# A change to a kernel

A Trainium2 kernel in Tile. Each change is traced through the code before it is run; then its result is given, and at the end why.

## The inputs

From the reference program:

~~~python
kernel_name = 'mk_xattn_ffn_d2_seqx_r4_45d20b'
~~~

The reference program's inputs, by name, type and shape:

~~~text
x: float32 [8, 512, 256]
ctx_512: float32 [8, 512, 128]
L0_xattn_Wk: float32 [256, 256]
L0_xattn_bk: float32 [256]
L0_xattn_Wq: float32 [256, 256]
L0_xattn_bq: float32 [256]
L0_xattn_Wv: float32 [256, 256]
L0_xattn_bv: float32 [256]
L0_xattn_Wck: float32 [128, 256]
L0_xattn_bck: float32 [256]
L0_xattn_Wcq: float32 [256, 256]
L0_xattn_bcq: float32 [256]
L0_xattn_Wcv: float32 [128, 256]
L0_xattn_bcv: float32 [256]
L0_xattn_Wp: float32 [256, 256]
L0_xattn_bp: float32 [256]
L0_ffn_w1: float32 [1024, 256]
L0_ffn_b1: float32 [1024]
L0_ffn_w2: float32 [256, 1024]
L0_ffn_b2: float32 [256]
L1_xattn_Wq: float32 [256, 256]
L1_xattn_bq: float32 [256]
L1_xattn_Wk: float32 [128, 256]
L1_xattn_bk: float32 [256]
L1_xattn_Wv: float32 [128, 256]
L1_xattn_bv: float32 [256]
L1_xattn_Wo: float32 [256, 256]
L1_xattn_bo: float32 [256]
L1_ffn_w1: float32 [1024, 256]
L1_ffn_b1: float32 [1024]
L1_ffn_w2: float32 [256, 1024]
L1_ffn_b2: float32 [256]
~~~

## The kernel

This version passes the check below. Parts that the changes do not touch are left out, as marked.

~~~python
import heapq
from contextlib import ExitStack
import concourse.bass as bass
from concourse import mybir
from concourse.masks import make_identity
F32 = mybir.dt.float32
F32R = mybir.dt.float32r
BF16 = mybir.dt.bfloat16
SYNC = mybir.DependencyInfo(mybir.DependencyClass.Sync, mybir.DependencyReason.DATA)
AF = mybir.ActivationFunctionType
ALU = mybir.AluOpType
AX = mybir.AxisListType
DRAM = bass.MemoryType.DRAM
NB, T, C, CC, H, D, FF = 8, 512, 256, 128, 16, 16, 1024
P = 128
NT = T // P
MAGIC = 12582912.0
NEG = -1e30
LN_EPS = 1e-5
VST = 20
NQK = 3
LEAD = 4.0
NEARLY = 5
TURNED = 3
FT = 2
BUFS = {
    "p": 14, "xa": 1, "xlt": 2, "cxt": 2, "qkt": 2, "ev": 2, "oc": 2, "rb": 1, "ys": 2, "yt": 1, "xb": 2,
    "fy": 1, "h": 1, "hq": 1, "hqt": 1, "xr": 1, "xqt": 2, "mx": 2, "vt": 2,
}
UNITS = (
    [(k, b) for b in range(6) for k in "SC"]
    + [("X", 0)]
    + [u for b in range(6, 8) for u in (("S", b), ("C", b), ("X", b - 5))]
    + [("X", b) for b in range(3, 8)]
)
NU = len(UNITS)
NG = 4 * NU
MAXS = {"X": [(p, (qt,)) for qt in range(NT) for p in (1, 0)]}
MAXS["S"] = [(p, qts) for qts in ((0, 2), (1,), (3,)) for p in (1, 0)]
EXPS = {"X": [(p, (kt,)) for kt in range(NT) for p in (0, 1)]}
EXPS["S"] = [(p, kts) for kts in ((0,), (1, 3), (2,)) for p in (0, 1)]
AVS = {"X": [(0,), (1,), (2,), (3,)], "S": [(0,), (1,), (2,), (3,)]}
for of in (MAXS, EXPS, AVS):
    of["C"] = of["X"]
MAX_STEPS, EXP_STEPS, AV_STEPS = (
    [(G, i) for G in range(NG) for i in range(len(of[UNITS[G // 4][0]]))] for of in (MAXS, EXPS, AVS)
)
CAPS = {"sm": 2, "st": 2, "av": 2, "gn": 3}
LAT = 0.06
PE_OUT = 0.2
SWITCH = 0.095
RATE = {
    "act": (0.171, 1 / 1202), "dve": (0.16, 1 / 962), "dve2": (0.16, 1 / 1500),
    "pool": (0.19, 1 / 1200), "pool2": (0.184, 1 / 471),
}
OVERLAP = {"act": 0.1, "dve": 0.085, "pool": 0.035}
class Plan:
    def __init__(self):
        self.clock = dict.fromkeys(("pe", "act", "dve", "pool", "sp", "dma"), 0.0)
        self.at = {}
        self.jobs = []
        self.rings = {tag: [0.0] * n for tag, n in BUFS.items()}
        self.free = dict.fromkeys(range(8), 0.0)
        self.caps = dict(CAPS)
        self.held = {use: [] for use in CAPS}
        self.turn = 0.0
        self.mode = "full"
    @property
    def now(self):
        return self.clock["pe"]
    def run(self, eng, us, *deps):
        t = max(self.clock[eng], self.now, *(d + LAT for d in deps)) + us
        self.clock[eng] = t - OVERLAP.get(eng, 0.0)
        return t
    def pe(self, cols, mode="full"):
        if mode != self.mode:
            self.clock["pe"] += SWITCH
            self.mode = mode
        self.clock["pe"] += 0.008 + cols / 2340
        return self.clock["pe"] + PE_OUT - LAT
    def would(self, kind, n, *deps):
        fixed, rate = RATE[kind]
        return max(self.clock[kind], self.now, *(d + LAT for d in deps)) + fixed + n * rate
    def op(self, kind, n, *deps):
        fixed, rate = RATE[kind]
        return self.run(kind.rstrip("2"), fixed + n * rate, *deps)
    def dma(self, kb, *deps, dims=2, rate=195):
        t = self.run("sp", 0.33 if dims == 2 else 0.65, *deps)
        self.clock["dma"] = max(self.clock["dma"], t + 0.95) + kb / rate
        return self.clock["dma"] + 0.35
    def until(self, *keys):
        while not all(k in self.at for k in keys):
            yield self.now + 0.2
        t = max((self.at[k] for k in keys), default=0.0)
        if t + LAT > self.now:
            yield t + LAT
        return t
    def take(self, tag):
        ring = self.rings[tag]
        while not ring:
            yield self.now + 0.2
        t = heapq.heappop(ring)
        if t + LAT > self.now:
            yield t + LAT
        return t
    def give(self, tag, t):
        heapq.heappush(self.rings[tag], t)
    def _best(self, use, n=1):
        if not self.caps[use]:
            return None
        now = self.now
        free = {i: max(t, now) for i, t in self.free.items()}
        if use == "sm":
            can = [(max(t, free[i + 1]), i) for i, t in free.items() if i % 2 == 0 and i + 1 in free]
            if not can:
                return None
            t, i = min(can)
            got = [i, i + 1]
        else:
            can = sorted((t, free.get(i ^ 1, 1e9) <= now, i) for i, t in free.items())
            if len(can) < n:
                return None
            got = [i for _, _, i in can[:n]]
            t = can[n - 1][0]
        held = self.held[use] = sorted(x for x in self.held[use] if x > now)
        k = len(held) - self.caps[use]
        if t <= now:
            t = max(self.free[i] for i in got)
        return max(t, held[k] if k >= 0 else 0.0), got
    def bank_at(self, use, n=1):
        best = self._best(use, n)
        return best and best[0]
    def bank_take(self, use, n=1):
        got = self._best(use, n)[1]
        self.caps[use] -= 1
        for i in got:
            del self.free[i]
        return got[0] if n == 1 else got
    def bank_give(self, use, i, t, last=True):
        if last:
            self.caps[use] += 1
            self.held[use].append(t)
        self.free[i] = t
        if use == "sm":
            self.free[i + 1] = t
    def start(self, job, prio=1):
        self.jobs.append([self.now, 0.0, prio, job])
    def run_jobs(self, before=None):
        while True:
            ready = [
                j for j in self.jobs if j[0] <= self.now and (not j[1] or before is None or j[0] < before)
            ]
            if not ready:
                return False
            j = min(ready, key=lambda j: (j[1] > 0, j[2], j[0]))
            was = self.now
            r = next(j[3], None)
            if r is None:
                self.jobs.remove(j)
            elif isinstance(r, tuple):
                j[0], j[1] = r[0], r[1]
            else:
                j[0], j[1] = r, 0.0
            if self.now > was:
                return True
FEED = {"rows": 2.2, "cols": 1.4, "full": 1.4}
PATIENCE = {"rows": 0.0, "cols": 3.0, "full": -3.0}
GQ, AHEAD = 4, 3
H1, H2 = {}, {}
DVE_HANDICAP = 0.3
class Readers:
    def __init__(self, eng, of, last):
        self.eng, self.of, self.last = eng, of, last
    def __getattr__(self, name):
        f = getattr(self.eng, name)
        def call(*args, **kw):
            r = f(*args, **kw)
            for a in (*args, *kw.values()):
                for i in self.of.get(a.tensor.name, ()) if isinstance(a, bass.AP) else ():
                    self.last[i][1].append(r.ins)
            return r
        return call
class Writer(Readers):
    def __init__(self, tc, *args):
        super().__init__(tc.nc.tensor, *args)
        self.tc = tc
    def matmul(self, out, *args, **kw):
        r = self.eng.matmul(out, *args, **kw)
        name = out.tensor.name
        for i in self.of[name]:
            if self.last[i][0] != name:
                for reader in self.last[i][1]:
                    self.tc.add_manual_dep(r.ins, reader.name, SYNC, reason="bank")
                self.last[i] = (name, [])
        return r
class Engines:
    def __init__(self, tc):
        nc = tc.nc
        with ExitStack() as guards:
            self.banks = [guards.enter_context(nc.psum_tensor(f"bank{i}", (P, T), F32)).ap() for i in range(8)]
        self.pairs = [
            nc.alloc_psum_tensor(f"pair{i}", (P, 2 * T), F32).ap().rearrange("p (a b) -> p a b", a=2) for i in range(4)
        ]
        of = {f"bank{i}": (i,) for i in range(8)}
        of.update({f"pair{i}": (2 * i, 2 * i + 1) for i in range(4)})
        last = [("", []) for _ in range(8)]
        self.tensor = Writer(tc, of, last)
        self.vector, self.scalar = (Readers(e, of, last) for e in (nc.vector, nc.scalar))
        self.gpsimd, self.sync = nc.gpsimd, nc.sync
def build(tc, A, out):
    nc = Engines(tc)
    ctx = ExitStack()
    ctx.enter_context(tc.manual_schedule())
    const = ctx.enter_context(tc.tile_pool(name="const", bufs=1))
    dram = ctx.enter_context(tc.tile_pool(name="dram", bufs=1, space=DRAM))
    work_stack, ffn_stack = ExitStack(), ExitStack()
    wp = work_stack.enter_context(tc.tile_pool(name="work", bufs=1))
    ffp = ffn_stack.enter_context(tc.tile_pool(name="ffn0", bufs=1, side="right"))
    plan = Plan()
    at, take, give, until = plan.at, plan.take, plan.give, plan.until
    op, dma = plan.op, plan.dma
    def tile(tag, shape, dtype, name, pool=wp):
        return pool.tile(shape, dtype, tag=tag, name=name, bufs=BUFS[tag])
    pairs, banks = nc.pairs, nc.banks
    def gen_bank():
        while (t := plan.bank_at("gn")) is None:
            yield plan.now + 0.2
        i = plan.bank_take("gn")
        if t + LAT > plan.now:
            yield pe_next(t)
        return banks[i], i
    def give_bank(i, t):
        plan.bank_give("gn", i, t)
    def pe_next(t=None):
        return (plan.now if t is None else t + LAT, 1.0)
    with tc.tile_pool(name="start", bufs=1) as start:
        ident_f = start.tile([P, P], F32, name="ident_f")
        make_identity(tc.nc, ident_f)
        ident_r = const.tile([P, P], F32R, name="ident_r")
        nc.vector.tensor_copy(ident_r, ident_f)
    ident = ident_r.bitcast(F32)
    mhalf = const.tile([P, NT], F32, name="mhalf")
    nc.vector.memset(mhalf, -0.5)
    zero = const.tile([P, 1], F32, name="zero")
    nc.vector.memset(zero, 0.0)
    one = const.tile([P, 1], F32, name="one")
    nc.vector.memset(one, 1.0)
    ones_sq = one.broadcast_to([P, P])
    ident2 = const.tile([P, 2, P], BF16, name="ident2")
    mask2 = const.tile([P, 2, P], BF16, name="mask2")
    with tc.tile_pool(name="start_b", bufs=1) as start:
        ident_b = start.tile([P, P], BF16, name="ident_b")
        nc.vector.tensor_copy(ident_b, ident)
        mask_b = start.tile([P, P], BF16, name="mask_b")
# ... lines 255 to 258 left out
        for dst, of in ((ident2, ident_b), (mask2, mask_b)):
# ... lines 260 to 262 left out
    qk_bias = wp.tile([P, 6, 2], F32, name="qk_bias")
    qk_t = [wp.tile([P, 4, 2, T], F32R, name=f"qk{i}") for i in range(NQK)]
    v_t = [wp.tile([P, NT, H * VST + 12], F32, name=f"v{i}") for i in range(BUFS["vt"])]
    def copy_ts(dst, src):
        nc.gpsimd.tensor_scalar(dst, src, 1.0, 0.0, ALU.mult, ALU.add)
    def evacuate(dst, src, n, *deps, bias=None):
        if plan.would("act", n, *deps) <= plan.would("dve", n, *deps) + DVE_HANDICAP:
            if bias is None:
                nc.scalar.copy(dst, src)
                return op("act", n, *deps)
            nc.scalar.activation(dst, src, AF.Identity, bias=bias)
            return op("act", n + 110, *deps)
        if bias is None:
            nc.vector.tensor_copy(dst, src)
        else:
            nc.vector.tensor_scalar(dst, src, bias, None, ALU.add)
        return op("dve", n, *deps)
    def turn(dst, src):
        nc.sync.dma_start(dst, src, transpose=True)
        t = plan.run("sp", 1.29)
        plan.clock["dma"] = max(plan.clock["dma"], t + 0.95) + 0.8
        return plan.clock["dma"] + 0.4
    def low_part(dst, full, high):
        nc.gpsimd.tensor_tensor(dst, full, high.bitcast(F32), ALU.subtract)
    def unmagic(dst, src):
        nc.gpsimd.tensor_scalar(dst, src, -MAGIC, 1.0, ALU.add, ALU.mult)
    WSRC = {}
    for key, names in (
        ("wa", ["Sq0", "Sq1", "Sk0", "Sk1", "Cq0", "Cq1", "Xq0", "Xq1"]),
        ("wb", ["Ck0", "Ck1", "Xk0", "Xk1"]),
        ("wv", ["Vs", "Wp", "Wo"]),
        ("wc", ["Vc", "Vx"]),
    ):
        for i, nm in enumerate(names):
            WSRC[nm] = A[key][i]
    BIDX = {"Sq": 0, "Sk": 1, "Cq": 2, "Ck": 3, "Xq": 4, "Xk": 5}
    WT = {nm: wp.tile([P, 2, 1 if nm in ("Ck", "Xk") else 2, P], F32, name=f"w_{nm}") for nm in BIDX}
    for nm in ("Vs", "Wp", "Wo", "Vc", "Vx"):
        WT[nm] = wp.tile([P, 1 if nm in ("Vc", "Vx") else 2, C], F32, name=f"w_{nm}")
    def weights_job():
        b6 = A["qk_bias"].rearrange("(g c d h) i u -> g c h d (i u)", g=2, c=2, h=2)
        for n, nm in enumerate(("Sq", "Sk", "Cq", "Ck", "Xq", "Xk")):
            for u in range(2):
                nk = WT[nm].shape[2]
                yield from take("oc")
                raw = tile("oc", [P, T], F32, f"raw_{nm}{u}")[:, : nk * P]
                nc.sync.dma_start(raw, WSRC[f"{nm}{u}"])
                t = dma(64 * nk)
                if n == 0 and u == 0:
                    for c, g, h in ((c, g, h) for c in range(2) for g in range(2) for h in range(2)):
                        p0 = 64 * c + 2 * g + h
# ... lines 314 to 316 left out
                for k in range(nk):
                    for h in range(2):
                        full = raw[:, k * P : (k + 1) * P].rearrange("p (g c d h) -> p h c d g", g=2, c=2, h=2)
                        dst = WT[nm][:, u, k].rearrange("p (c d g h) -> p h c d g", c=2, g=2, h=2)
                        (nc.vector if n < 2 else nc.gpsimd).tensor_copy(dst[:, h], full[:, h])
                        t = plan.run("dve" if n < 2 else "pool", 0.2)
                give("oc", t)
                at["w", nm, u] = t
            if n == 1:
                for v in ("Vs", "Vc", "Vx", "Wp", "Wo"):
                    nc.sync.dma_start(WT[v].rearrange("p k m -> p (k m)"), WSRC[v])
                    at["w", v] = dma(256)
    xlt, uses = {}, {}
    def used(key, tag, t):
        uses[key][0] -= 1
        uses[key][1] = max(uses[key][1], t)
        if not uses[key][0]:
            give(tag, uses[key][1])
    def stats(x, nm):
        st = wp.tile([P, NT, 6], F32, tag="bnst", name=f"st_{nm}", bufs=3)
        mv = wp.tile([P, NT, 2], F32, tag="bnmv", name=f"mv_{nm}", bufs=3)
        r = wp.tile([P, NT], F32, tag="rstd", name=f"r_{nm}", bufs=3)
        neg = wp.tile([P, NT], F32, tag="nmean", name=f"nm_{nm}", bufs=3)
# ... lines 340 to 351 left out
    def normalise(dst, src, nm, r, t):
        nc.gpsimd.tensor_scalar(dst, src, nm[:, t : t + 1], 1.0, ALU.add, ALU.mult)
        nc.gpsimd.tensor_scalar(dst, dst, r[:, t : t + 1], 0.0, ALU.mult, ALU.add)
        return plan.run("pool", 0.95)
# ... lines 356 to 359 left out
        x = tile("xa", [P, NT, C], F32, f"xa_{nm}")
# ... lines 361 to 373 left out
        xlt[key] = tile("xlt", [P, 2, T], F32, f"xlt_{nm}")
# ... lines 375 to 386 left out
        at[key] = tm
    def ctx_job(key, b, nm):
        yield from take("cxt")
        xlt[key] = tile("cxt", [P, 1, T], F32, f"cxt_{nm}")
        uses[key] = [3, 0.0]
        nc.sync.dma_start(xlt[key][:, 0], A["ctxT"][b])
        at[key] = dma(256)
    KIND = {
# ... lines 395 to 398 left out
    def src_key(kind, b, which):
        return (("K", kind, b), "cxt") if which == "K" else ((which, b), "xlt")
    qkt_t = {}
    def prep_job(n):
        kind, b = UNITS[n // 2]
        u = n % 2
        yield from take("qkt")
        tt = tile("qkt", [P, 4, T], F32R, f"qkt{n}")
# ... lines 407 to 435 left out
        qkt_t[n] = (tt.bitcast(F32), tl)
        at["qkt", n] = max(tl[0], th)
    def stack_job(n):
        yield from until(("qkt", n))
        tf, tl = qkt_t.pop(n)
        if n >= NQK:
            yield from until(("exp", 2 * (n - NQK) + 1))
        dst = qk_t[n % NQK].bitcast(F32)
        for r, parts in enumerate((slice(0, 4, 3), slice(1, 4, 2), slice(0, 3, 2))):
            yield (at["qkt", n] if r < 2 else tl[1]) + LAT
            for c in range(2):
                nc.sync.dma_start(
# ... lines 448 to 450 left out
                t = dma(256, dims=3)
        at["stack", 2 * n] = at["stack", 2 * n + 1] = t
        give("qkt", t)
    VW = {"S": ("Vs", "S"), "C": ("Vc", "K"), "X": ("Vx", "K")}
    def vprep_job(un):
        kind, b = UNITS[un]
        nm, which = VW[kind]
        key, ring = src_key(kind, b, which)
        if un == 0:
            yield from until(("qkt", 1))
        yield from until(key, ("w", nm))
        xs = xlt[key]
        nk = xs.shape[1]
        yield from take("vt")
        for t0 in (0, 2):
# ... lines 466 to 476 left out
            give_bank(pb, t)
        used(key, ring, tm)
        at["v", un] = t
    mx_t = {}
    def masks(ps, c, blocks, lhs, rhs):
        n = len(range(*blocks.indices(NT)))
        diag = ps.rearrange("p (a b) -> p a b", b=P)[:, blocks]
        rows = slice(64 * c, 64 * c + 64)
        for k in range(2):
            nc.tensor.matmul(
                diag, lhs[rows, k], rhs[rows, k].unsqueeze(1).broadcast_to([64, n, P]), start=False, stop=k == 1
            )
    def max_ready(s):
        G, i = MAX_STEPS[s]
        t = plan.bank_at("sm")
        if ("stack", G) not in at or t is None or (i == 0 and G % 2 == 0 and not plan.rings["mx"]):
            return None
        return max(at["stack", G], t)
    def max_one(s):
        G, i = MAX_STEPS[s]
        kind, _ = UNITS[G // 4]
        p, qts = MAXS[kind][i]
        n = G // 2
        if i == 0 and G % 2 == 0:
            heapq.heappop(plan.rings["mx"])
            mx_t[n] = tile("mx", [P, 2, 4, NT], F32, f"mx{n}")
        pb = plan.bank_take("sm")
        ps = pairs[pb // 2]
        pair = 2 * (G % 2) + p
        size = [(qt + 1) * P if kind == "S" else T for qt in qts]
        offs = [sum(size[:x]) for x in range(len(qts))]
        for off, w, qt in zip(offs, size, qts):
            for c in range(2):
                q, k = (qk_t[n % NQK][64 * c : 64 * c + 48, pair, x] for x in range(2))
                nc.tensor.matmul(
                    ps[:, c, off : off + w], q[:, qt * P : (qt + 1) * P], k[:, :w],
                    start=off == 0, stop=kind != "S",
                )
        t = plan.pe(sum(size), mode="rows")
        if kind == "S":
            first = size[0] // P - 1
            step = size[-1] // P
            for c in range(2):
                masks(ps[:, c], c, slice(first, first + (len(qts) - 1) * step + 1, step), ident2, mask2)
            t = plan.pe(2 * len(qts) * P, mode="rows")
        for off, w, qt in zip(offs, size, qts):
            nc.vector.tensor_reduce(
                mx_t[n][:, :, pair, qt], ps[:, :, off : off + w], AX.X, ALU.max, negate=True
            )
            t = op("dve", 2 * w, t)
        plan.bank_give("sm", pb, t)
        if s + 1 == len(MAX_STEPS) or MAX_STEPS[s + 1][0] != G:
            at["max", G] = t
    def rows_job(n):
        yield from until(("max", 2 * n), ("max", 2 * n + 1))
        m = mx_t.pop(n).rearrange("p c g t -> p t c g")
        hl = wp.tile([P, NT, 2, 2, 4], F32R, tag="mhl", name=f"mhl{n}", bufs=1)
        nc.vector.tensor_copy(hl[:, :, :, 0], m)
# ... lines 535 to 539 left out
        for qt in range(NT):
            nc.tensor.matmul(
                ps[:16, qt * P : (qt + 1) * P], hl[:, qt].rearrange("p c a g -> p (c a g)"), ident_r,
                start=True, stop=True,
            )
        t = plan.pe(2 * T)
        row = wp.tile([16, T], F32R, tag="mrow", name=f"mrow{n}", bufs=1)
        t = evacuate(row, ps[:16], T, t)
        give_bank(pb, t)
        yield t + LAT
        for c in range(2):
            nc.sync.dma_start(
                qk_t[n % NQK].bitcast(F32)[64 * c + 48 : 64 * c + 50, :, 0], row.bitcast(F32)[8 * c : 8 * c + 8]
            )
            t = dma(16, dims=3)
        at["rows", 2 * n] = at["rows", 2 * n + 1] = t
    p_t, p_at, av_t, scr_o = {}, {}, {}, {}
    def exp_ready(s):
        G, _ = EXP_STEPS[s]
        t = plan.bank_at("st", 2)
        if ("rows", G) not in at or t is None or len(plan.rings["p"]) < 2:
            return None
        return max(at["rows", G], t)
    def exp_one(s):
        G, i = EXP_STEPS[s]
        kind, _ = UNITS[G // 4]
        p, kts = EXPS[kind][i]
        n = G // 2
        pair = 2 * (G % 2) + p
        pb = plan.bank_take("st", 2)
        tp = [heapq.heappop(plan.rings["p"]) for _ in range(2)]
        pt = [tile("p", [P, T], F32, f"p{G}_{i}_{c}") for c in range(2)]
        ps, off = [banks[x] for x in pb], 0
        for kt in kts:
            q0 = kt * P if kind == "S" else 0
            w = T - q0
            for c in range(2):
                q, k = (qk_t[n % NQK][64 * c : 64 * c + 50, pair, x] for x in range(2))
                nc.tensor.matmul(
                    ps[c][:, off : off + w], k[:, kt * P : (kt + 1) * P], q[:, q0:],
                    start=off == 0, stop=kind != "S",
                )
                p_t[G, kt, 2 * p + c] = pt[c][:, off : off + w]
            off += w
        t = plan.pe(off, mode="rows")
        if s + 1 == len(EXP_STEPS) or EXP_STEPS[s + 1][0] != G:
            at["exp", G] = t
        if kind == "S":
            step = (T - kts[0] * P) // P
            for c in range(2):
                masks(ps[c], c, slice(0, (len(kts) - 1) * step + 1, step), mask2, ident2)
            t = plan.pe(2 * len(kts) * P, mode="rows")
        tm = t
        for c in range(2):
            nc.scalar.activation(pt[c][:, :off], ps[c][:, :off], AF.Exp, scale=0.25)
            t = op("act", off, tm, tp[c])
            plan.bank_give("st", pb[c], t, c == 1)
        for kt in kts:
            p_at[G, kt, p] = t
    def av_ready(s):
        G, i = AV_STEPS[s]
        t = 0.0 if i else plan.bank_at("av")
        ps = [p_at.get((G, kt, p)) for kt in AVS[UNITS[G // 4][0]][i] for p in range(2)]
        if ("v", G // 4) not in at or None in ps or t is None:
            return None
        return max(*ps, at["v", G // 4], t)
    def av_part(s):
        G, i = AV_STEPS[s]
        un, g = G // 4, G % 4
        kind, _ = UNITS[un]
        kts = AVS[kind][i]
        if i == 0:
            av_t[G] = plan.bank_take("av")
        last = i == len(AVS[kind]) - 1
        for kt in kts:
            for j in range(4):
                h = 4 * g + j
                p = p_t.pop((G, kt, j))
                n = p.shape[-1]
                nc.tensor.matmul(
                    banks[av_t[G]][32 * j : 32 * j + 32, T - n :], v_t[un % 2][:, kt, h * VST : h * VST + 32],
                    p, start=kt == 0, stop=kt == kts[-1] and last,
                )
            t = plan.pe(4 * n + 30, mode="cols")
        for _ in range(2 * sum(ks[0] in kts for _, ks in EXPS[kind])):
            give("p", t)
        if last:
            at["av", G] = t
            if g == 3:
                give("vt", t)
    def evac_job(G):
        yield from until(("av", G))
        n = G // 2
        if G % 2 == 0:
            scr_o[n] = dram.tile([8, 32, T], F32, tag="scro", name=f"scro{n}", bufs=3)
        yield from take("ev")
        ev = tile("ev", [P, T], F32, f"ev{G}")
        i = av_t.pop(G)
        t = evacuate(ev, banks[i], T)
        plan.bank_give("av", i, t)
        yield t + LAT
        nc.sync.dma_start(scr_o[n][4 * (G % 2) : 4 * (G % 2) + 4].rearrange("h r n -> (h r) n"), ev)
        at["o", G] = dma(256)
        give("ev", at["o", G])
    y_t, ysum = {}, {}
    def post_job(n):
        kind, b = UNITS[n // 2]
        u = n % 2
        yield from until(("o", 2 * n + 1))
        zt = wp.tile([P, 32], F32, tag="z", name=f"z{n}", bufs=2)
        nc.sync.dma_start(zt, scr_o[n][:, D, :].rearrange("h (i e) -> h i e", e=32))
        t = dma(16, dims=3)
        yield from take("oc")
        o = tile("oc", [P, T], F32, f"oc{n}")
        nc.sync.dma_start(o, scr_o.pop(n)[:, :D, :])
        to = dma(256, dims=3)
        yield t + LAT
        r = wp.tile([P, 32], F32, tag="zr", name=f"zr{n}", bufs=2)
        nc.vector.reciprocal(r, zt)
        yield plan.run("dve", 0.27) + LAT
        d = dram.tile([8, T], F32, tag="scrz", name=f"scrz{n}", bufs=2)
        nc.sync.dma_start(d.rearrange("h (i e) -> h i e", e=32), r)
        yield dma(16) + LAT
        yield from take("rb")
        rb = tile("rb", [P, T], F32, f"rb{n}")
        nc.sync.dma_start(rb, d.unsqueeze(1).broadcast_to([8, D, T]))
        yield max(dma(256, dims=3), to) + LAT
        if kind == "S":
            yield from take("ys")
            y = ysum[b, u] = tile("ys", [P, T], F32, f"ys{n}")
            nc.gpsimd.tensor_tensor(y, o, rb, ALU.mult)
            t = op("pool2", T)
            give("rb", t)
            give("oc", t)
            at["ys", b, u] = t
            return
        if u == 0:
            yield from take("yt")
            y_t[kind, b] = tile("yt", [P, 2, T], F32, f"yt{n}")
        y = y_t[kind, b][:, u]
        nc.gpsimd.tensor_tensor(y, o, rb, ALU.mult)
        t = op("pool2", T)
        give("rb", t)
        give("oc", t)
        if kind == "C":
            nc.gpsimd.tensor_tensor(y, y, ysum.pop((b, u)), ALU.add)
            t = op("pool2", T)
            give("ys", t)
        at["y", kind, b, u] = t
    xb_t = {}
    def outproj_job(kind, b):
        key = ("0" if kind == "C" else "1", b)
        cvec = "c0" if kind == "C" else "c1"
        n = 2 * UNITS.index((kind, b))
        yield from until(("o", 2 * n + 1), cvec, *([("x3", b)] if kind == "X" else []))
        yield from take("xb")
        xb = xb_t[key] = tile("xb", [P, NT, C], F32, f"xb_{key[0]}{b}")
        nc.sync.dma_start(xb, A["x"][b] if kind == "C" else x3_d[b])
        yield dma(512) + LAT
        for t in range(NT):
            nc.gpsimd.tensor_tensor(xb[:, t], xb[:, t], W[cvec], ALU.add)
            yield op("pool2", C)
        nm = "Wp" if kind == "C" else "Wo"
        yield from until(("y", kind, b, 0), ("y", kind, b, 1), ("w", nm))
        yt = y_t.pop((kind, b))
        for t0 in (0, 2):
            ps, pb = yield from gen_bank()
            for t in (t0, t0 + 1):
                for k in range(2):
                    yield pe_next()
                    nc.tensor.matmul(
                        ps[:, (t - t0) * C : (t - t0 + 1) * C], yt[:, k, t * P : (t + 1) * P], WT[nm][:, k],
                        start=(k == 0), stop=(k == 1),
                    )
                    tm = plan.pe(4 * C)
            x = xb[:, t0 : t0 + 2, :]
            nc.vector.tensor_tensor(x, ps.rearrange("p (t c) -> p t c", t=2), x, ALU.add)
            t = op("dve", T, tm)
            give_bank(pb, t)
        give("yt", tm)
        at["x2" if kind == "C" else "x4", b] = t
    def last_heads_job():
        key = ("X", NB - 1)
        yield from until(("y", *key, 0))
        yt = y_t[key]
        yield from take("rb")
        ytok = tile("rb", [P, T], F32, "ytok").rearrange("p (t h d) -> p t h d", t=NT, d=D)
        for i, G in enumerate((NG - 2, NG - 1)):
            yield from take("oc")
            yield from until(("av", G))
            o = tile("oc", [P, T], F32, f"ol{i}")
            bank = av_t.pop(G)
            t = evacuate(o, banks[bank], T)
            plan.bank_give("av", bank, t)
            yield pe_next(t)
            ps, pb = yield from gen_bank()
            for k in range(NT):
                nc.tensor.matmul(ps[:, k * P : (k + 1) * P], o[:, k * P : (k + 1) * P], ident, start=True, stop=True)
            t = plan.pe(4 * T)
            give("oc", t)
            ps4 = ps.rearrange("p (t h r) -> p t h r", t=NT, h=4)
            rz = wp.tile([P, 32], F32, tag="zr", name=f"rz{i}", bufs=2)[:, :16].rearrange("p (t h) -> p t h", t=NT)
# ... lines 742 to 756 left out
    def last_proj_job():
# ... lines 758 to 760 left out
        xb = tile("xb", [P, NT, C], F32, f"xb_1{b}")
# ... lines 762 to 767 left out
        yt = y_t["X", b]
# ... lines 769 to 788 left out
        st = wp.tile([P, NT, 6], F32, tag="bnst", name="st_l", bufs=3)
        mv = wp.tile([P, NT, 2], F32, tag="bnmv", name="mv_l", bufs=3)
        rs = wp.tile([P, NT], F32, tag="rstd", name="r_l", bufs=3)
# ... lines 792 to 836 left out
    x2_d = dram.tile([NB, P, NT, C], F32, name="x2_d")
    x3_d = dram.tile([NB, P, NT, C], F32, name="x3_d")
    x4_d = dram.tile([NB, P, NT, C], F32, name="x4_d")
    y4_d = dram.tile([NB, P, NT, C], F32, name="y4_d")
    W = {}
    def row_bcast(name, n, pool):
        t = pool.tile([P, n], F32, name=f"bc_{name}")
        nc.sync.dma_start(t, A[name].broadcast_to([P, n]))
        return t
    def clip_recip(dst_inv, src, lo):
        nc.vector.tensor_scalar(src, src, lo, None, ALU.max)
        nc.vector.reciprocal(dst_inv, src)
    def small(n, tag, nm):
        return ffp.tile([P, n], F32, tag=tag, name=nm, bufs=2)
    def store_x2(b, x, t):
        yield t + LAT
        nc.sync.dma_start(x2_d[b], x)
        at["x2d", b] = dma(512)
        give("xb", at["x2d", b])
# ... lines 856 to 997 left out
    def ffn0_weights_job():
# ... lines 999 to 1001 left out
        for name, shape, ws in (("w1", [2, FF], "ws1"), ("w2", [8, C], "ws2")):
            W[name] = ffp.tile([P] + shape, BF16, name=f"l0{name}")
# ... lines 1004 to 1007 left out
            s = wp.tile([P, 4], F32, name=f"l0{name}s")
# ... lines 1009 to 1017 left out
            W[ws] = ffp.tile([P, 1], F32, name=f"l0{ws}")
            inv = ffp.tile([P, 1], F32, name=f"l0{ws}i")
# ... lines 1020 to 1033 left out
    w1q_d = dram.tile([P, 2, FF], BF16, name="w1q_d")
    w2q_d = dram.tile([P, 8, C], BF16, name="w2q_d")
    wsc = const.tile([P, 2], F32, name="wsc")
    amax4 = const.tile([P, NB + 1], F32, name="amax4")
    def all_max(ps, src, dst):
        nc.tensor.matmul(ps[:, :P], src.broadcast_to([P, P]), ident, start=True, stop=True)
        nc.vector.tensor_reduce(dst, ps[:, :P], AX.X, ALU.max)
    def ffn1_weights_job():
        yield from until("ffn0", ("exp", 20))
        for i, (name, shape, dst) in enumerate((("w1", [2, FF], w1q_d), ("w2", [8, C], w2q_d))):
# ... lines 1044 to 1047 left out
            s = wp.tile([P, 4], F32, name=f"l1{name}s")
# ... lines 1049 to 1058 left out
            inv = wp.tile([P, 1], F32, name=f"l1{name}i")
# ... lines 1060 to 1074 left out
    def cvec_job(name, wkey, vcols, brow, after):
# ... lines 1076 to 1080 left out
        vs = [wp.tile([P, 2], F32, name=f"cv{i}_{name}") for i in range(len(vcols))]
        for v, col in zip(vs, vcols):
            nc.sync.dma_start(v, A[col])
            dma(1)
        W[name] = row_bcast(brow, C, wp)
        yield dma(256) + LAT
        for v in vs[1:]:
# ... lines 1088 to 1097 left out
        at[name] = op("dve", C, t)
        give_bank(pb, at[name])
    def ln4_job(b):
        yield from until(("x4", b))
        x = xb_t.pop(("1", b))
        nc.sync.dma_start(x4_d[b], x)
        tx = dma(512)
# ... lines 1105 to 1108 left out
        for t in range(NT):
            te = normalise(y[:, t, :], x[:, t, :], neg, r, t)
        give("xb", max(te, tx))
        yield te + LAT
        nc.sync.dma_start(y4_d[b], y)
        te = dma(512)
        a = wp.tile([P, 2], F32, tag="a4", name=f"a4{b}", bufs=2)
        for t in range(0, NT, 2):
            nc.vector.tensor_reduce(
                a[:, t // 2 : t // 2 + 1], y[:, t : t + 2], AX.XY, ALU.max, apply_absolute_value=True
            )
            yield op("dve", 2 * C)
# ... lines 1121 to 1124 left out
    def init_job():
        yield from take("ev")
        ones = tile("ev", [4, T], F32, "ones_rows")
        nc.gpsimd.memset(ones, 1.0)
        t1 = plan.run("pool", 0.5)
        for i, t in enumerate(qk_t):
# ... lines 1131 to 1137 left out
            if i == 1:
                for v in v_t:
# ... lines 1140 to 1143 left out
                    plan.run("pool", 1.3)
        give("ev", te)
    def series(jobs):
        for j in jobs:
            yield from j
    def inputs_jobs():
        for kind, b in UNITS:
            if kind == "S":
                yield from ln_job(("S", b), lambda b=b: A["x"][b], f"s{b}", 7)
            else:
                yield from ctx_job(("K", kind, b), b, f"{kind}{b}")
            if kind == "X":
                yield from ln_job(("X", b), lambda b=b: x3_d[b], f"x{b}", 2)
    plan.start(series(rows_job(n) for n in range(2 * NU)), 0)
    plan.start(series(evac_job(G) for G in range(NG - 2)), 0)
# ... lines 1159 to 1161 left out
    plan.start(series(prep_job(n) for n in range(2 * NU)), 2)
    plan.start(series(stack_job(n) for n in range(2 * NU)), 0)
    plan.start(series(vprep_job(un) for un in range(NU)), 2)
    plan.start(series(post_job(n) for n in range(2 * NU - 1)), 1)
    plan.start(series(outproj_job(k, b) for k, b in UNITS[:-1] if k != "S"), 1)
    early = {"y4": {}}
    def early_job():
        yield from until("l1w")
        ffn_stack.close()
        pool = early["pool"] = ctx.enter_context(tc.tile_pool(name="early", bufs=1, side="right"))
        early["w1q"] = pool.tile([P, 2, FF], BF16, name="w1q")
        nc.sync.dma_start(early["w1q"], w1q_d)
        early["b1c"] = pool.tile([P, 8], F32, name="b1c")
        early["magic"] = pool.tile([P, 2], F32, name="magic")
# ... lines 1176 to 1179 left out
        for b in range(NEARLY):
            yield from until(("y4", b))
            early["y4"][b] = pool.tile([P, NT, C], F32, tag="y4", name=f"y4_{b}", bufs=NEARLY)
            nc.sync.dma_start(early["y4"][b], y4_d[b])
            dma(512)
    plan.start(series(ffn0_in_job(b) for b in range(NB)), 1)
    plan.start(series([ffn0_job(b) for b in range(NB)] + [early_job()]), 1)
    plan.start(series(ln4_job(b) for b in range(NB - 1)), 1)
    plan.start(cvec_job("c0", "wp_raw", ["l0_bv", "l0_bcv"], "l0_bp", ("exp", 0)), 4)
    plan.start(series([ffn0_weights_job(), ffn1_weights_job()]), 1)
    plan.start(last_heads_job(), 0)
    plan.start(last_proj_job(), 1)
    plan.start(turn_job(), 5)
    plan.start(cvec_job("c1", "wo_raw", ["l1_bv"], "l1_bo", ("exp", 20)), 4)
    def place(steps, s):
        if s == len(steps):
            return NG
        G, i = steps[s]
        return G + i / sum(g == G for g, _ in steps[max(0, s - 8) : s + 9])
    m_at = [place(MAX_STEPS, s) for s in range(len(MAX_STEPS) + 1)]
    e_at = [place(EXP_STEPS, s) for s in range(len(EXP_STEPS) + 1)]
    m = e = a = 0
    idle = 0
    while plan.jobs or a < len(AV_STEPS):
        ready = {
            "a": av_ready(a) if a < len(AV_STEPS) else None,
            "e": exp_ready(e) if e < len(EXP_STEPS) else None,
            "m": max_ready(m) if m < len(MAX_STEPS) else None,
        }
        can = {k: t is not None and t + LAT <= plan.now for k, t in ready.items()}
        before = plan.now
        ahead = m_at[m] - e_at[e]
        feed = {"m": plan.clock["dve"] - before, "e": plan.clock["act"] - before}
        can["m"] = can["m"] and ahead < LEAD
        urgent = [(feed[k], k) for k in "me" if can[k] and feed[k] < FEED[plan.mode]]
        if plan.run_jobs(0.0 if urgent else ready["a"] - PATIENCE[plan.mode] if can["a"] else None):
            idle = 0
            continue
        if any(can.values()):
            k = min(urgent)[1] if urgent else "a" if can["a"] else min((feed[k], k) for k in "me" if can[k])[1]
            if k == "a":
                av_part(a)
                a += 1
            elif k == "m":
                max_one(m)
                m += 1
            else:
                exp_one(e)
                e += 1
            idle = 0
        else:
            times = [t + LAT for t in ready.values() if t is not None] + [max(j[0], plan.now) for j in plan.jobs]
            plan.clock["pe"] = max(before + 1e-3, min(times, default=before))
            idle += 1
            assert idle < 20000, (m, e, a)
    work_stack.close()
    fp = ctx.enter_context(tc.tile_pool(name="tail", bufs=1))
    E = early["pool"]
    w1q, b1c = early["w1q"], early["b1c"]
    magic, unmag = early["magic"][:, 0:1], early["magic"][:, 1:2]
    w2q = fp.tile([P, 8, C], BF16, name="w2q")
    y4 = {}
    def batch_tile(b, what):
        pool, tag, bufs = (E, "y4", NEARLY) if b < NEARLY else (fp, "y4b", NB - NEARLY)
        return pool.tile([P, NT, C], F32, tag=tag, name=f"{what}_{b}", bufs=bufs)
    for b in range(NB):
        y4[b] = early["y4"].get(b)
        if y4[b] is None:
            y4[b] = batch_tile(b, "y4")
            nc.sync.dma_start(y4[b], y4_d[b])
    nc.sync.dma_start(w2q, w2q_d)
    b2r = row_bcast("l1_b2", C, fp)
    def scales(col, widx, nm):
        s = E.tile([P, 3], F32, name=f"sc_{nm}")
        all_max(banks[0], col, s[:, 0:1])
        nc.vector.tensor_scalar(s[:, 0:1], s[:, 0:1], 1e-6, 1.0 / 127.0, ALU.max, ALU.mult)
        nc.vector.reciprocal(s[:, 1:2], s[:, 0:1])
        nc.vector.tensor_tensor(s[:, 2:3], s[:, 0:1], wsc[:, widx : widx + 1], ALU.mult)
        return s
    am = E.tile([P, 2], F32, name="am")
# ... lines 1260 to 1262 left out
    g = fp.tile([P, 8, NB, T], F32, name="g")
    gmax = fp.tile([P, 2 * NB + 3], F32, name="gmax")
# ... lines 1265 to 1268 left out
    def quantise(b):
        y = y4[b]
        if b < TURNED:
            yq = yt_t[b] = E.tile([P, 2, T], BF16, tag="yt", name=f"tyt{b}", bufs=2)
# ... lines 1273 to 1277 left out
        else:
            yq = fp.tile([P, NT, C], BF16, tag="yq", name=f"tyq{b}", bufs=2)
            nc.gpsimd.tensor_scalar(y, y, sx[:, 1:2], MAGIC, ALU.mult, ALU.add)
            unmagic(yq, y)
            yt = E.tile([P, NT, 2, P], BF16, tag="yt", name=f"tyt{b}", bufs=2)
            turn(yt.rearrange("p t k n -> p (t k) n"), yq.rearrange("p t c -> p (t c)"))
            yt_t[b] = yt.rearrange("p t k n -> p k t n")
        x4[b] = batch_tile(b, "x4")
        nc.sync.dma_start(x4[b], x4_d[b])
    quantise(0)
    b1s = E.tile([P, 8], F32, name="b1s")
    nc.vector.tensor_scalar(b1s, b1c, sx[:, 2:3], None, ALU.mult)
    quantise(1)
    for b in range(NB):
        yt = yt_t[b]
        for f in range(8):
            ps = banks[2 + (8 * b + f) % 6]
            for k in range(2):
                nc.tensor.matmul(ps, w1q[:, k, f * P : (f + 1) * P], yt[:, k, :], start=(k == 0), stop=(k == 1))
            nc.scalar.activation(g[:, f, b, :], ps, AF.Gelu, scale=sx[:, 2:3], bias=b1s[:, f : f + 1])
            if f == 1 and b + 2 < NB:
                quantise(b + 2)
            for i, (bc, f0, f1) in enumerate(cuts):
                if (bc, f1) == (b, f + 1):
                    nc.vector.tensor_reduce(
                        gmax[:, i : i + 1], g[:, f0:f1, b, :], AX.XY, ALU.max, apply_absolute_value=True
                    )
    nc.vector.tensor_reduce(am[:, 1:2], gmax[:, : len(cuts)], AX.X, ALU.max)
    sg = scales(am[:, 1:2], 1, "g")
    b2s = fp.tile([P, C], F32, name="b2s")
    tail = Plan()
    KINDS = {"act": (0.28, 1 / 1200), "dve": (0.07, 1 / 1920), "pool": (0.24, 1 / 1200)}
    gq_t, gq_at = {}, {}
    def quickest(n, dep, handicap):
        end = {k: max(tail.clock[k], dep + LAT) + f + n * r + handicap.get(k, 0.0) for k, (f, r) in KINDS.items()}
        k = min(end, key=end.get)
        tail.clock[k] = end[k] - handicap.get(k, 0.0)
        return k, tail.clock[k]
    def quantise_g(i):
        b, t2 = i // 2, i % 2
        gq = gq_t[i] = fp.tile([P, 8, C], BF16, tag="gq", name=f"gq{i}", bufs=GQ)
        step = 4 if i == 0 else 8
        first = []
        for f in range(0, 8, step):
            gs = g[:, f : f + step, b, t2 * C : (t2 + 1) * C]
            k, t = quickest(step * C, 0.0, H1)
            if k == "act":
                nc.scalar.activation(gs, gs, AF.Identity, scale=sg[:, 1:2], bias=magic)
            elif k == "dve":
                nc.vector.tensor_scalar(gs, gs, sg[:, 1:2], MAGIC, ALU.mult, ALU.add)
            else:
                nc.gpsimd.tensor_scalar(gs, gs, sg[:, 1:2], MAGIC, ALU.mult, ALU.add)
            first.append((f, gs, t))
        for f, gs, t in first:
            dst = gq[:, f : f + step]
            k, t = quickest(step * C, t, H2)
            if k == "act":
                nc.scalar.activation(dst, gs, AF.Identity, bias=unmag)
            elif k == "dve":
# ... lines 1337 to 1340 left out
    def add_b2(b):
        for t in range(NT):
            nc.gpsimd.tensor_tensor(x4[b][:, t], x4[b][:, t], b2s, ALU.add)
            tail.clock["pool"] += 0.69
    for i in range(AHEAD):
        quantise_g(i)
    nc.vector.tensor_scalar(b2s, b2r, sg[:, 2:3], None, ALU.mult)
    add_b2(0)
    for i in range(2 * NB):
        b, t2 = i // 2, i % 2
        if i + AHEAD < 2 * NB:
            quantise_g(i + AHEAD)
        if t2 == 0 and b + 1 < NB:
            add_b2(b + 1)
        gq = gq_t.pop(i)
# ... lines 1356 to 1375 left out
    def wa(w):
        return [w[:, perm[u]].reshape(2, P, P).transpose(1, 0, 2).reshape(P, 2 * P) for u in range(2)]
    def wide(w, n):
        k = w.shape[0] // P
        return w.reshape(k, P, n).transpose(1, 0, 2)
# ... lines 1381 to 1408 left out
def kernel(**inputs):
# ... lines 1410 to 1414 left out
    A = {
        k[3:]: nc.dram_tensor(k, a.shape, mybir.dt.from_np(a.dtype), kind="ExternalInput").ap()
        for k, a in arrays.items()
    }
    out = nc.dram_tensor("out_0", (NB, P, NT, C), F32, kind="ExternalOutput").ap()
# ... lines 1420 to 1425 left out
~~~

## The check

Each version is built for the chip and then run in the instruction-level simulator with its race detector on. The run must end, and the outputs must be finite and agree with the reference within bounds. A version can fail by a data race, a semaphore race, a deadlock, NaN or inf, wrong values, a read of memory that it has not written, or a refusal by the build. The simulator fills memory that was never written with NaN and refuses most reads of bytes that still belong to an earlier tile. Tile gives a tile its slot at its first write; tiles of one tag take their slots in the order in which the code first writes them, while other ready work may be reordered; a deadlock over slots is found when the kernel is built. The race detector takes semaphore waits and drains, with what follows from them, as order. Queue order serves between TensorE's matmuls and transposes, except in the row-tile case below; on another engine it does not order a compute instruction's write after an earlier compute instruction's read, whatever the distance. It also counts as data races, when nothing orders them, two engines on one PSUM bank and 32-partition quadrant, reads included; two matmuls from different row tiles of one tiling mode into one bank and quadrant; and two Pool instructions in which different Q7 cores both read or both write the same 16 partitions, the cores being counted from each operand's start partition. A wait on an engine's compute instruction covers its earlier compute instructions. Most reads of SBUF or PSUM bytes last written under another tensor's name are refused, padding included.

## Change 1, to the kernel above

~~~diff
--- before.py
+++ after.py
@@ -18,13 +18,14 @@
 NEG = -1e30
 LN_EPS = 1e-5
 VST = 20
+NP = 14
 NQK = 3
 LEAD = 4.0
 NEARLY = 5
 TURNED = 3
 FT = 2
 BUFS = {
-    "p": 14, "xa": 1, "xlt": 2, "cxt": 2, "qkt": 2, "ev": 2, "oc": 2, "rb": 1, "ys": 2, "yt": 1, "xb": 2,
+    "xa": 1, "xlt": 2, "cxt": 2, "qkt": 2, "ev": 2, "oc": 2, "rb": 1, "ys": 2, "yt": 1, "xb": 2,
     "fy": 1, "h": 1, "hq": 1, "hqt": 1, "xr": 1, "xqt": 2, "mx": 2, "vt": 2,
 }
 UNITS = (
@@ -48,7 +49,7 @@
 CAPS = {"sm": 2, "st": 2, "av": 2, "gn": 3}
 LAT = 0.06
 PE_OUT = 0.2
-SWITCH = 0.095
+SWITCH = 0.165
 RATE = {
     "act": (0.171, 1 / 1202), "dve": (0.16, 1 / 962), "dve2": (0.16, 1 / 1500),
     "pool": (0.19, 1 / 1200), "pool2": (0.184, 1 / 471),
@@ -65,6 +66,7 @@
         self.held = {use: [] for use in CAPS}
         self.turn = 0.0
         self.mode = "full"
+        self.p_free = [(0.0, i) for i in range(NP)]
     @property
     def now(self):
         return self.clock["pe"]
@@ -553,11 +555,11 @@
             )
             t = dma(16, dims=3)
         at["rows", 2 * n] = at["rows", 2 * n + 1] = t
-    p_t, p_at, av_t, scr_o = {}, {}, {}, {}
+    p_t, p_at, p_slots, av_t, scr_o = {}, {}, {}, {}, {}
     def exp_ready(s):
         G, _ = EXP_STEPS[s]
         t = plan.bank_at("st", 2)
-        if ("rows", G) not in at or t is None or len(plan.rings["p"]) < 2:
+        if ("rows", G) not in at or t is None or len(plan.p_free) < 2:
             return None
         return max(at["rows", G], t)
     def exp_one(s):
@@ -567,8 +569,8 @@
         n = G // 2
         pair = 2 * (G % 2) + p
         pb = plan.bank_take("st", 2)
-        tp = [heapq.heappop(plan.rings["p"]) for _ in range(2)]
-        pt = [tile("p", [P, T], F32, f"p{G}_{i}_{c}") for c in range(2)]
+        tp, slots = zip(*(heapq.heappop(plan.p_free) for _ in range(2)))
+        pt = [wp.tile([P, T], F32, tag=f"p{slots[c]}", name=f"p{G}_{i}_{c}", bufs=1) for c in range(2)]
         ps, off = [banks[x] for x in pb], 0
         for kt in kts:
             q0 = kt * P if kind == "S" else 0
@@ -596,6 +598,7 @@
             plan.bank_give("st", pb[c], t, c == 1)
         for kt in kts:
             p_at[G, kt, p] = t
+        p_slots[G, kts[-1], p] = slots
     def av_ready(s):
         G, i = AV_STEPS[s]
         t = 0.0 if i else plan.bank_at("av")
@@ -621,8 +624,9 @@
                     p, start=kt == 0, stop=kt == kts[-1] and last,
                 )
             t = plan.pe(4 * n + 30, mode="cols")
-        for _ in range(2 * sum(ks[0] in kts for _, ks in EXPS[kind])):
-            give("p", t)
+            for x in range(2):
+                for slot in p_slots.pop((G, kt, x), ()):
+                    heapq.heappush(plan.p_free, (t, slot))
         if last:
             at["av", G] = t
             if g == 3:
~~~

### Trace

1. The diff, hunk by hunk.
 - Constants: adds `NP = 14`, removes `"p": 14` from `BUFS`, so `plan.rings` and `tile()` lose tag "p".
 - `SWITCH` goes from 0.095 to 0.165; this is planner time only, but it can move the emitted order of every job.
 - `Plan.__init__`: adds `self.p_free`, a list of 14 (time, slot) pairs.
 - `p_slots` dict is added, and `exp_ready` tests `len(plan.p_free) < 2`.
 - `exp_one` pops two (time, slot) pairs and makes the two [128, 512] F32 tiles under tags `p0`..`p13`, `bufs=1`.
 - `exp_one` records `p_slots[G, kts[-1], p] = slots`.
 - `av_part` drops the counted `give("p", t)` and pushes back the recorded slots inside the `kt` loop.
 No PSUM bank, semaphore, shape or engine operand is edited.

2. Python forms. `tp, slots = zip(*(heapq.heappop(plan.p_free) for _ in range(2)))` pops (0.0, 0) and (0.0, 1) on the first trip, giving `tp = (0.0, 0.0)` and `slots = (0, 1)`. The later use `op("act", off, tm, tp[c])` gets a float. The initial list is sorted, hence a valid heap, and the slot number makes the pairs distinct. `NP` stands above the class. `tail = Plan()` builds an unused `p_free` and harmless rings. The name is legal everywhere it is printed.

3. Leftover users of the old ring. Printed uses of "p" as a tag are the pop, the `tile("p", ...)`, the length test and the `give`; all four are replaced. `give("p"` does not remain in `av_part`. Left-out lines of `last_heads_job`, `last_proj_job` and others could name the tag, which the printed lines do not show; the printed borrowers there use "rb" and "oc".

4. Do the 14 tags each hold at most one live tile? First trips, unit ("S", 0), G = 0, EXPS order by kts (0,), (1,3), (2,), each with p 0 and 1. Steps 0 to 5 take slots 0-1, 2-3, 4-5, 6-7, 8-9, 10-11. Records: keys (0,0,0), (0,0,1), (0,3,0), (0,3,1), (0,2,0), (0,2,1). A slot in use is absent from `p_free`, so no other tile can be created on its tag until it is pushed back. Unused slots with time 0.0 sort ahead of any returned one, so slots 12 and 13 go to the seventh step.

5. Is a slot returned before the last read of its tile? The suspicious tile is kts (1,3): kt 1 occupies columns 0 to 383 and kt 3 columns 384 to 511 of the same tile. AV order is 0, 1, 2, 3. At kt 0, `p_slots.pop((G, 0, x), ())` returns four slots after the four matmuls of kt 0. At kt 1 no key (G,1,x) exists, so nothing is returned although its columns were read. At kt 2 the four of (2,) return. At kt 3 the four of (1,3) return, after the matmuls reading columns 384 to 511. The key is `kts[-1]` = 3, which is the later of the two in AV order, so every read of the tile is emitted before any new tile of that tag. The removed count returned capacity at `ks[0]` = 1 instead; the new form is later and exact.

6. Middle trip, kind X or C. EXPS has kts of one element each, so kt = 0..3 each have records for p 0 and 1, four slots per kt. Eight steps need 16 slots, more than 14. Can planning stall? The steps for kt 0 hold four slots, and `av_ready` for i = 0 needs only p_at for kt 0 with p 0 and 1. Seven steps can be outstanding; the AV for kt 0 can then run and frees four. When the preceding group still holds slots, all of its exps came earlier in EXP order, so its AV parts can go first. For S all six steps hold 12, which fits 14, and AV kt 1 needing the (1,3) exps does not wait on a slot freed later. The loop progresses so long as AV banks and v tiles arrive, which the edit does not touch.

7. Last trip: G = NG-1, kind X. Step with kts (3,) records (G,3,p); AV kt 3 pops it and pushes back to the heap. Nothing is read from `p_free` after that except by length. The number of slots pushed equals the number popped for every group: 12 for S, 16 for the others.

8. Order at run time. The ACT write `nc.scalar.activation(pt[c][:, :off], ...)` is the first write of the new tile, so it gets its slot there. On a one-buffer tag that needs the release of the former tile, which depends on its accessors: the ACT write and the AV matmuls, all emitted earlier by step 5. The edge PE read to ACT write is therefore generated by the slot release, without a cycle. The AV matmul reads after the write through the same tile. Different engines, but both edges come from the tile, not from queue order.

9. Unwritten or stale bytes. For kts (2,) `off` ends at 256 and columns 256 to 511 are never written by this tile; `p_t[G, kt, 2*p + c] = pt[c][:, off : off + w]` limits reads to columns 0 to 255. With (0,) all 512 are written and with (1,3) 384 + 128 = 512. No read reaches the former tenant's bytes.

10. Space. Before: 14 × 2048 B under one tag. After: 14 tags × 1 × 2048 B = 28672 B, unchanged. Do the tag names collide? Printed tags of `wp` are such as "xa", "z", "zr", "mhl", "mrow"; none is `p` plus a number. Names `p{G}_{i}_{c}` are unchanged.

11. `SWITCH`. It reaches only `self.clock["pe"]`. Could the moved order break a producer-consumer rule? `stack_job` rewrites `qk_t[n % NQK]` after `until(("exp", 2 * (n - NQK) + 1))`; `rows_job` writes its rows after both `max` keys, and `exp_ready` requires `rows`. Those are emission gates, not time guesses. PSUM banks: `bank_take` deletes from `free` and `bank_give` is called after the reader is emitted; the bank/pair aliasing is closed by `add_manual_dep(r.ins, reader.name, SYNC, ...)`.

12. Tags without a ring: "scro" is written by `evac_job` and last read by `post_job`. Could post fall three units behind evac? `post_job(n)` waits on "oc", "rb", "ys" and "yt", so such lag is conceivable, and a longer pe switch slows the AV side, which feeds evac, rather than post. The same question stands for "bnst" with `bufs=3`, whose users are partly left out. The printed lines do not show a lag of that size.

13. Weighing. The slot bookkeeping is exact and order is generated by tile releases. The riskiest new access is the ACT write into a reused `p{slot}` while the (1,3) tile is pending its kt 3 read; `p_slots[G, kts[-1], p] = slots` closes it. The residue is the shifted schedule meeting a fixed-count tag, possible but unsupported by a printed line. The forecast is a pass.

Verdict before the run: it passes the check (chance of passing: 85 in 100).

### Result

The version passed the check. It also gave the right result on a Trainium2 chip.

## Why change 1 passed

A near version deadlocked:

~~~text
DeadlockException: Deadlock detected!
Tile p11_3_0_2127 (needed by I-2137, InstActivation from kernel.py::181) is waiting for a slot of tag 'p' of pool 'work' (bufs=14); all of that tag's slots are held by p10_2_0_1998, p10_2_1_1999, p10_3_0_2021, p10_3_1_2022, p10_4_0_2036, p10_4_1_2037, p10_5_0_2062, p10_5_1_2063, p11_0_0_2072, p11_0_1_2073, p11_1_0_2095, p11_1_1_2096, p11_2_0_2110, p11_2_1_2111.
If the tiles on a line above must be live at the same time, raise bufs= for their tag or give some of them another tag.
  line 1469, in kernel: with tile.TileContext(nc) as tc:
~~~

From that version to this one (the hunks that bear on the fault; 7 others are left out):

~~~diff
--- before.py
+++ after.py
@@ -19,4 +19,5 @@
 LN_EPS = 1e-5
 VST = 20
+NP = 14
 NQK = 3
 LEAD = 4.0
@@ -25,5 +26,5 @@
 FT = 2
 BUFS = {
-    "p": 14, "xa": 1, "xlt": 2, "cxt": 2, "qkt": 2, "ev": 2, "oc": 2, "rb": 1, "ys": 2, "yt": 1, "xb": 2,
+    "xa": 1, "xlt": 2, "cxt": 2, "qkt": 2, "ev": 2, "oc": 2, "rb": 1, "ys": 2, "yt": 1, "xb": 2,
     "fy": 1, "h": 1, "hq": 1, "hqt": 1, "xr": 1, "xqt": 2, "mx": 2, "vt": 2,
 }
@@ -67,4 +67,5 @@
         self.turn = 0.0
         self.mode = "full"
+        self.p_free = [(0.0, i) for i in range(NP)]
     @property
     def now(self):
@@ -168,5 +166,5 @@
             if self.now > was:
                 return True
-FEED = {"rows": 2.4, "cols": 1.2, "full": 1.2}
+FEED = {"rows": 2.2, "cols": 1.4, "full": 1.4}
 PATIENCE = {"rows": 0.0, "cols": 3.0, "full": -3.0}
 GQ, AHEAD = 4, 3
@@ -560,9 +556,9 @@
             t = dma(16, dims=3)
         at["rows", 2 * n] = at["rows", 2 * n + 1] = t
-    p_t, p_at, av_t, scr_o = {}, {}, {}, {}
+    p_t, p_at, p_slots, av_t, scr_o = {}, {}, {}, {}, {}
     def exp_ready(s):
         G, _ = EXP_STEPS[s]
         t = plan.bank_at("st", 2)
-        if ("rows", G) not in at or t is None or len(plan.rings["p"]) < 2:
+        if ("rows", G) not in at or t is None or len(plan.p_free) < 2:
             return None
         return max(at["rows", G], t)
@@ -574,6 +570,6 @@
         pair = 2 * (G % 2) + p
         pb = plan.bank_take("st", 2)
-        tp = [heapq.heappop(plan.rings["p"]) for _ in range(2)]
-        pt = [tile("p", [P, T], F32, f"p{G}_{i}_{c}") for c in range(2)]
+        tp, slots = zip(*(heapq.heappop(plan.p_free) for _ in range(2)))
+        pt = [wp.tile([P, T], F32, tag=f"p{slots[c]}", name=f"p{G}_{i}_{c}", bufs=1) for c in range(2)]
         ps, off = [banks[x] for x in pb], 0
         for kt in kts:
@@ -603,4 +599,5 @@
         for kt in kts:
             p_at[G, kt, p] = t
+        p_slots[G, kts[-1], p] = slots
     def av_ready(s):
         G, i = AV_STEPS[s]
@@ -628,6 +625,7 @@
                 )
             t = plan.pe(4 * n + 30, mode="cols")
-        for _ in range(2 * sum(ks[0] in kts for _, ks in EXPS[kind])):
-            give("p", t)
+            for x in range(2):
+                for slot in p_slots.pop((G, kt, x), ()):
+                    heapq.heappush(plan.p_free, (t, slot))
         if last:
             at["av", G] = t
~~~

The weakest place is the S tile for `(1, 3)`: one tile holds kt 1 and kt 3, and AV runs kt 0, 1, 2, 3, so its last read is at kt 3.

`p_slots[G, kts[-1], p] = slots` files its slots under 3. The pop in `av_part` finds nothing at kt 1 and pushes four slots back after the kt 3 matmuls. Since `exp_one` tags the tile `p{slot}` with `bufs=1` and `av_part` pushes that slot back only at `kts[-1]`, a tag comes back only after its former tile's last reader has been emitted.

The near version counted `ks[0] in kts`, giving four "p" credits at kt 1. Its message fits that exactly. G = 10 is an S group. Held are p10_2 to p10_5 (8 tiles) and p11_0 to p11_2 (6 tiles): 14. After kt 0 and kt 1 of G = 10 the planner had returned 8 of 12, so it counted 4 + 6 = 10 held and let p11_3 go. All of p10_2 to p10_5 are still held, so the kt 2 matmuls that free p10_4 and p10_5 and the kt 3 matmuls that free p10_2 and p10_3 stand later in the emitted order.

The count `ks[0]` also stood in the passing kernel before the change. What protected it there is likely only the planned order; `FEED` differs in the near version, and no run separates that. The deciding rule, slots held until the last reader, comes from the message and the Tile rules.

The trace in hindsight. The forecast was right, by the right cause: step 5 decided it, finding that `kts[-1]` is the later kt and that the old count returned at `ks[0]` = 1. It did not follow that early return to a deadlock.

Step 3 is false in "the printed borrowers there use "rb" and "oc"": `last_proj_job` prints `tile("xb", ...)`. Step 12 is loose in "three units behind": `scro` is made once per n, two per unit.

Step 12's claim that a longer switch slows AV rather than post was a guess. Steps 3 and 12 rested partly on left-out lines. The result settles the doubts over `scro`, `bnst` and other uses of tag "p" for this schedule.

To carry over. When a planner counts free slots for a tile shared by several consumers, check that the credit is returned at the last consumer in emitted order, here `kts[-1]` and not `ks[0]`; a passing schedule may hide an early credit.
